# A change to a kernel

A Trainium2 kernel in Tile for eight cores. Each change is traced through the code before it is run; then its result is given, and at the end why.

## The inputs

From the reference program:

~~~python
kernel_name = 'mk_vit_tower_d1_tok_img512_r4_93eed6'
~~~

The reference program's inputs, by name, type and shape, before any split over the cores:

~~~text
x: bfloat16 [16, 3, 96, 96]
L0_tok_w: bfloat16 [128, 768]
L0_tok_b: bfloat16 [128]
L0_attn_w_q_u: bfloat16 [128, 512]
L0_attn_w_k_u: bfloat16 [128, 512]
L0_attn_w_v_u: bfloat16 [128, 512]
L0_attn_w_q_c: bfloat16 [128, 512]
L0_attn_w_k_c: bfloat16 [128, 512]
L0_attn_w_v_c: bfloat16 [128, 512]
L0_attn_w_out: bfloat16 [512, 128]
L0_ffn_Wg: bfloat16 [128, 8]
L0_ffn_W1: bfloat16 [8, 128, 512]
L0_ffn_b1: bfloat16 [8, 512]
L0_ffn_W2: bfloat16 [8, 512, 128]
L0_ffn_b2: bfloat16 [8, 128]
~~~

## The kernel

This version passes the check below.

~~~python
import concourse.bass as bass
from concourse import mybir
BF = mybir.dt.bfloat16
F32 = mybir.dt.float32
U32 = mybir.dt.uint32
ACT = mybir.ActivationFunctionType
ALU = mybir.AluOpType
AX = mybir.AxisListType
NEG = -1.0e30
EPS = 1e-5
EPS_HI = 0.0179443359375
EPS_LO = -5.5789947509765625e-05
def input_shard_spec():
    return {"x": (("core_a", "core_b", "hbm"), None, None, None)}
def kernel(tc, ins, outs):
    nc = tc.nc
    with (
        tc.sbuf_pool(name="sb", bufs=1) as sb,
        tc.psum_pool(name="ps", bufs=1) as ps,
        tc.manual_schedule(),
    ):
        _body(tc, nc, ins, outs, sb, ps)
def _body(tc, nc, ins, outs, sb, ps):
    x = ins["x"]
    out = outs[0]
    PE, DVE, AC, PL, SP = nc.tensor, nc.vector, nc.scalar, nc.gpsimd, nc.sync
    def f2(t):
        return t.rearrange("p a b -> p (a b)")
    def S(name, shape, dt=BF):
        return sb.tile(shape, dt, name=name)
    def P(name, shape, bank, dt=F32):
        return ps.tile(shape, dt, name=name, offset=bank * 2048)
    def mm(o, l, r, start, stop):
        PE.matmul(o, l, r, start=start, stop=stop, skip_group_check=True)
    w_sb = S("w_sb", [128, 784])
    x_sb = S("x_sb", [64, 12, 96])
    SP.dma_start(out=w_sb[:, 0:768], in_=ins["L0_tok_w"][:, :])
    xv = x[:, :, :, :].rearrange("b c (hp ph) w -> c b ph hp w", ph=16)
    ones1 = S("ones1", [128, 128])
    DVE.memset(ones1[:], 1.0)
    DVE.memset(x_sb[32:64].rearrange("p a b -> p (a b)").bitcast(U32), 0x3F803F80)
    def load_x(e, c, b):
        e.dma_start(out=x_sb[16 * c:16 * c + 16, 6 * b:6 * b + 6, :], in_=xv[c, b])
    load_x(AC, 0, 0)
    load_x(SP, 1, 0)
    load_x(AC, 2, 0)
    load_x(SP, 1, 1)
    load_x(AC, 2, 1)
    AC.preload_act_table_set("natural_log_exp_and_others")
    wts = {}
    for nme in ["k_u", "q_u", "v_u", "q_c", "k_c", "v_c"]:
        wts[nme] = S("w" + nme, [128, 512])
        SP.dma_start(out=wts[nme][:], in_=ins["L0_attn_w_" + nme][:, :])
    wo = S("wo", [128, 4, 128])
    SP.dma_start(out=wo[:], in_=ins["L0_attn_w_out"][:, :].rearrange("(c p) e -> p c e", p=128))
    w1 = S("w1", [128, 8, 512])
    w2 = S("w2", [128, 32, 128])
    w1v = ins["L0_ffn_W1"][:, :, :].rearrange("e d f -> d e f")
    w2v = ins["L0_ffn_W2"][:, :, :].rearrange("e (fb f) d -> f (e fb) d", f=128)
    for hlf in range(2):
        SP.dma_start(out=w1[:, 4 * hlf:4 * hlf + 4, :], in_=w1v[:, 4 * hlf:4 * hlf + 4, :])
    for hlf in range(2):
        SP.dma_start(out=w2[:, 16 * hlf:16 * hlf + 16, :], in_=w2v[:, 16 * hlf:16 * hlf + 16, :])
    ident = S("ident", [128, 128])
    cmat = S("cmat", [128, 129])
    onesm = S("onesm", [128, 128])
    zero1 = S("zero1", [128, 1])
    maskc = S("maskc", [128, 4, 36])
    masks = S("masks", [128, 4, 36])
    maska = S("maska", [128, 36])
    maskr = S("maskr", [128, 36])
    a_bd = S("a_bd", [128, 8, 128])
    p_bd = S("p_bd", [128, 8, 72])
    vT = S("vT", [128, 4, 2, 64])
    sq = S("sq", [128, 2, 64])
    b1t = S("b1t", [128, 128])
    b2t = S("b2t", [128, 128])
    two72 = S("two72", [128, 72])
    sel = S("sel", [128, 32, 144])
    epst = S("epst", [128, 1], F32)
    wg = S("wg", [128, 8])
    mhalf = S("mhalf", [72, 1], F32)
    PL.memset(mhalf[:], -0.5)
    DVE.memset(zero1[:], 0.0)
    DVE.memset(w_sb[:, 768:784], 0.0)
    DVE.memset(cmat[:, 128:129], 1.0 / 128)
    DVE.memset(epst[:], EPS)
    DVE.memset(onesm[:], 1.0 / 128)
    DVE.memset(sq[:], 0.0)
    PL.affine_select(
        out=ident[:], in_=ones1[:], pattern=[[-1, 128]], compare_op=ALU.is_equal,
        fill=0.0, base=0, channel_multiplier=1,
    )
    PL.dma_start(out=w_sb[:, 768:769], in_=ins["L0_tok_b"][:].unsqueeze(1))
    load_x(PL, 0, 1)
    DVE.tensor_scalar(cmat[:, 0:128], ident[:], 1.0 / 128, None, ALU.subtract)
    mrs = S("mrs", [128, 72])
    epsr = S("epsr", [128, 1])
    DVE.memset(mrs[:], 0.0)
    DVE.memset(epsr[:], 0.0)
    DVE.memset(epsr[0:1], EPS_HI)
    DVE.memset(epsr[32:33], EPS_LO)
    DVE.memset(a_bd[:], 0.0)
    DVE.memset(p_bd[:], 0.0)
    DVE.memset(vT[:], 0.0)
    for im in range(2):
        sl = slice(64 * im, 64 * im + 64)
        PL.affine_select(
            out=masks[sl], in_=zero1[sl].unsqueeze(1).broadcast_to([64, 4, 36]),
            pattern=[[0, 4], [-1, 36]], compare_op=ALU.is_gt, fill=NEG, base=0, channel_multiplier=1,
        )
    for im in range(2):
        sl = slice(64 * im, 64 * im + 64)
        PL.affine_select(
            out=maska[sl], in_=ones1[sl, 0:36], pattern=[[1, 36]], compare_op=ALU.is_ge,
            fill=0.0, base=0, channel_multiplier=-1,
        )
    for im in range(2):
        sl = slice(64 * im, 64 * im + 64)
        PL.affine_select(
            out=maskc[sl], in_=zero1[sl].unsqueeze(1).broadcast_to([64, 4, 36]),
            pattern=[[0, 4], [-1, 36]], compare_op=ALU.is_ge, fill=NEG, base=0, channel_multiplier=1,
        )
    PL.memset(b1t[:], 0.0)
    PL.memset(b2t[:], 0.0)
    PL.memset(two72[:], 2.0)
    PL.dma_start(out=wg[:], in_=ins["L0_ffn_Wg"][:, :])
    PL.dma_start(out=b1t[0:32, :], in_=ins["L0_ffn_b1"][:, :].rearrange("e (fb f) -> (e fb) f", f=128))
    PL.dma_start(out=b2t[0:8, :], in_=ins["L0_ffn_b2"][:, :])
    ndum = [0]
    def warm(n, bank):
        dm = P(f"dm{ndum[0]}", [128, 128], bank)
        ndum[0] += 1
        for _ in range(n):
            mm(dm[:], ones1[:], ones1[:], True, True)
    warm(20, 7)
    wT = S("wT", [64, 16, 129])
    wview = w_sb[:, :].rearrange("e (m q) -> e q m", q=16)
    qord = list(range(2, 16)) + [0, 1]
    g0 = 0
    for g, gn in enumerate([3, 3, 3, 3, 2, 2]):
        qs = qord[g0:g0 + gn]
        g0 += gn
        pw = P(f"pwT{g}", [64, 3, 129], g)
        for j, q in enumerate(qs):
            mm(pw[0:49, j, :], wview[:, q], cmat[:], True, True)
        dst = wT[0:49, qs[0]:qs[0] + len(qs), :]
        if g % 2 == 0:
            DVE.tensor_copy(dst, pw[0:49, 0:len(qs)])
        else:
            AC.copy(dst, pw[0:49, 0:len(qs)])
    xq = x_sb[:, :, :].rearrange("p bh (wp q) -> p q (bh wp)", q=16)
    hT = P("hT", [128, 72], 6)
    for i, q in enumerate(qord):
        mm(hT[:], wT[0:49, q, 0:128], xq[0:49, q], i == 0, i == 15)
    hc = S("hc", [128, 72])
    sqv = sq[:, :, 0:36]
    AC.activation(sqv, hT[:].rearrange("p (a b) -> p a b", a=2), ACT.Square)
    DVE.tensor_copy(hc[:], hT[:])
    hlo = S("hlo", [128, 72])
    DVE.tensor_tensor(hlo[:], hT[:], hc[:], ALU.subtract)
    warm(7, 7)
    pj = {}
    def proj(nme, bank):
        pt = P("p" + nme, [128, 4, 72], bank)
        for blk in range(4):
            mm(pt[:, blk, :], wts[nme][:, 128 * blk:128 * blk + 128], hc[:], True, True)
        pj[nme] = pt
    varp = P("varp", [128, 73], 4)
    mm(varp[:, 0:72], onesm[:], sqv, True, True)
    mm(varp[:, 72:73], sq[:].rearrange("p a b -> p (a b)"), onesm[:, 0:1], True, True)
    proj("k_u", 0)
    proj("q_u", 2)
    proj("v_u", 1)
    proj("q_c", 5)
    proj("k_c", 6)
    lnv = S("lnv", [128, 73], F32)
    rst = S("rst", [128, 73], F32)
    AC.activation(lnv[:], varp[:], ACT.Ln, bias=epst[:])
    AC.activation(rst[:], lnv[:], ACT.Exp, scale=-0.5)
    rcol = rst[:, 72:73]
    qk = {n: S("s" + n, [128, 4, 72]) for n in ["k_u", "q_u", "v_u", "q_c", "k_c"]}
    rb = rst[:, 0:72].unsqueeze(1).broadcast_to([128, 4, 72])
    DVE.tensor_scalar(qk["k_u"][:], pj["k_u"][:], 1.0 / 16, None, ALU.mult)
    DVE.tensor_tensor(qk["q_u"][:], pj["q_u"][:], rb, ALU.mult)
    AC.copy(qk["v_u"][:], pj["v_u"][:])
    AC.preload_act_table_set("exp_and_others")
    PL.tensor_scalar(maskr[:], maska[:], rcol, None, ALU.mult)
    wos = S("wos", [128, 4], F32)
    womn = S("womn", [128, 4])
    wt64 = S("wt64", [128, 4, 64], F32)
    wt32 = S("wt32", [128, 4, 32], F32)
    PL.tensor_tensor(wt64[:], wo[:, :, 0:64], wo[:, :, 64:128], ALU.add)
    PL.tensor_tensor(wt32[:], wt64[:, :, 0:32], wt64[:, :, 32:64], ALU.add)
    PL.tensor_copy(sel[:], ident[:, 0:32].unsqueeze(2).broadcast_to([128, 32, 144]))
    DVE.tensor_tensor(qk["q_c"][:], pj["q_c"][:], rb, ALU.mult)
    DVE.tensor_tensor(qk["k_c"][:], pj["k_c"][:], rb, ALU.mult)
    wgc = S("wgc", [128, 8])
    wgp = P("wgp", [128, 8], 3)
    mm(wgp[:], cmat[:, 0:128], wg[:], True, True)
    DVE.tensor_copy(wgc[:], wgp[:])
    def scores(p, hp, lname, rname, start):
        for hh in range(4):
            for im in range(2):
                mm(
                    p[64 * im:64 * im + 36, 36 * hh:36 * hh + 36],
                    qk[lname][64 * hp:64 * hp + 64, hh, 36 * im:36 * im + 36],
                    qk[rname][64 * hp:64 * hp + 64, hh, 36 * im:36 * im + 36],
                    start, True,
                )
    sg = P("sg", [128, 2, 512], 0)
    for hp in range(2):
        mm(sg[:, hp, 0:144], ident[:], f2(masks[:]), True, False)
    for hp in range(2):
        scores(sg[:, hp, :], hp, "k_u", "q_u", False)
    aps = []
    for hp, bank in ((0, 2), (1, 4)):
        a = P(f"ap{hp}", [128, 144], bank)
        scores(a, hp, "v_u", "q_c", True)
        aps.append(a)
    th = S("th", [128, 2, 4, 36])
    for hp in range(2):
        AC.activation(f2(th[:, hp]), sg[:, hp, 0:144], ACT.Tanh, scale=rcol)
    for hp in range(2):
        for im in range(2):
            sl = slice(64 * im, 64 * im + 36)
            DVE.tensor_tensor(
                a_bd[sl, 4 * hp:4 * hp + 4, 64 * im:64 * im + 36],
                aps[hp][sl].rearrange("p (b c) -> p b c", b=4),
                maskr[sl].unsqueeze(1).broadcast_to([36, 4, 36]),
                ALU.mult,
            )
    wog = S("wog", [128, 4, 9])
    DVE.tensor_reduce(wos[:], wt32[:], AX.X, ALU.add)
    DVE.tensor_scalar(womn[:], wos[:], -1.0 / 128, None, ALU.mult)
    DVE.tensor_scalar(wog[:, :, 8], wos[:], 1.0 / 128, None, ALU.mult)
    scp = []
    def causal(hp, bank):
        p = P(f"sc{hp}", [128, 144], bank)
        scp.append(p)
        mm(p[:], ident[:], f2(maskc[:]), True, False)
        scores(p, hp, "q_c", "k_c", False)
    causal(0, 6)
    wotp = P("wotp", [128, 4, 128], 7)
    for hh in range(4):
        mm(wotp[:, hh, :], wo[:, hh, :], ident[:], True, True)
    proj("v_c", 3)
    sus = []
    for hp, bank in ((0, 5), (1, 4)):
        su = P(f"su{hp}", [128, 4, 36], bank)
        for hh in range(4):
            mm(su[:, hh, :], a_bd[:, 4 * hp + hh, :], ones1[:, 0:36], True, False)
            mm(su[:, hh, :], a_bd[:, 4 * hp + hh, :], th[:, hp, hh, :], False, True)
        sus.append(su)
    causal(1, 2)
    t2 = S("t2", [128, 2, 144], F32)
    for hp in range(2):
        AC.activation(t2[:, hp], f2(sus[hp][:]), ACT.Tanh, scale=1.0 / 32)
    AC.copy(vT[:, :, :, 0:36], pj["v_c"][:].rearrange("p a (b c) -> p a b c", b=2))
    woT = S("woT", [128, 4, 128])
    AC.copy(woT[:], wotp[:])
    warm(4, 1)
    vw = S("vw", [128, 8, 128])
    vwps = []
    def vhead(hp, hh):
        return vT[64 * hp:64 * hp + 64, hh].rearrange("p a b -> p (a b)")
    def vout(hp):
        vwp = P(f"vwp{hp}", [128, 4, 128], hp)
        vwps.append(vwp)
        for hh in range(4):
            sl = slice(64 * hp, 64 * hp + 64)
            mm(vwp[:, hh, :], vhead(hp, hh), wo[sl, hh, :], True, False)
            mm(vwp[:, hh, :], vhead(hp, hh), womn[sl, hh:hh + 1].broadcast_to([64, 128]), False, True)
    vout(0)
    misc = P("misc", [128, 104], 4)
    for hh in range(4):
        mm(misc[:, 8 * hh:8 * hh + 8], woT[:, hh, :], wgc[:], True, True)
    for i, q in enumerate(qord):
        mm(misc[0:1, 32:104], wT[0:49, q, 128:129], xq[0:49, q], i == 0, i == 15)
    vout(1)
    AC.copy(wog[:, :, 0:8], misc[:, 0:32].rearrange("p (a b) -> p a b", b=8))
    vwg = S("vwg", [128, 8, 9])
    vgps = []
    for hp, bank in ((0, 6), (1, 5)):
        vgp = P(f"vgp{hp}", [128, 4, 9], bank)
        vgps.append(vgp)
        for hh in range(4):
            mm(vgp[:, hh, :], vhead(hp, hh), wog[64 * hp:64 * hp + 64, hh, :], True, True)
    u = S("u", [128, 2, 144], F32)
    z = S("z", [128, 2, 144], F32)
    m = S("m", [128, 2, 4], F32)
    d = S("d", [128, 2, 4, 36], F32)
    pe = S("pe", [128, 2, 4, 36])
    sm = S("sm", [128, 2, 4], F32)
    rs = S("rs", [128, 2, 4], F32)
    pn = S("pn", [128, 2, 4, 36])
    zv = [z[:, hp].rearrange("p (h k) -> p h k", k=36) for hp in range(2)]
    for hp in range(2):
        DVE.scalar_tensor_tensor(u[:, hp], t2[:, hp], 1.0, f2(sus[hp][:]), ALU.add, ALU.mult)
    for hp in range(2):
        DVE.scalar_tensor_tensor(z[:, hp], u[:, hp], -0.25, scp[hp][:], ALU.mult, ALU.add)
    for hp in range(2):
        DVE.tensor_reduce(m[:, hp], zv[hp], AX.X, ALU.max)
    for hp in range(2):
        DVE.tensor_tensor(d[:, hp], zv[hp], m[:, hp].unsqueeze(2).broadcast_to([128, 4, 36]), ALU.subtract)
        AC.activation(pe[:, hp], d[:, hp], ACT.Exp, scale=0.125)
    AC.copy(mrs[0:1], misc[0:1, 32:104])
    for hp in range(2):
        AC.activation(vw[:, 4 * hp:4 * hp + 4], vwps[hp][:], ACT.Copy, scale=rcol)
    for hp in range(2):
        DVE.tensor_reduce(sm[:, hp], pe[:, hp], AX.X, ALU.add)
    for hp in range(2):
        DVE.reciprocal(rs[:, hp], sm[:, hp])
    for hp in range(2):
        DVE.tensor_tensor(pn[:, hp], pe[:, hp], rs[:, hp].unsqueeze(2).broadcast_to([128, 4, 36]), ALU.mult)
    for hp in range(2):
        DVE.tensor_scalar(vwg[:, 4 * hp:4 * hp + 4], vgps[hp][:], rcol, None, ALU.mult)
    warm(14, 7)
    for hp in range(2):
        h4 = slice(4 * hp, 4 * hp + 4)
        ptps = [P(f"ptp{hp}{im}", [128, 4, 36], ((4, 3), (2, 6))[hp][im]) for im in range(2)]
        for im in range(2):
            for hh in range(4):
                mm(ptps[im][64 * im:64 * im + 36, hh, :], pn[:, hp, hh, :],
                   ident[:, 64 * im:64 * im + 36], True, True)
        DVE.tensor_copy(p_bd[0:36, h4, 0:36], ptps[0][0:36])
        AC.copy(p_bd[64:100, h4, 36:72], ptps[1][64:100])
    acc = P("acc", [72, 129], 7)
    mm(acc[:, 128:129], two72[:], epsr[:], True, True)
    mm(acc[:, 0:128], hc[:], ident[:], True, False)
    mm(acc[:, 0:128], hlo[:], ident[:], False, False)
    for h in range(8):
        mm(acc[:, 0:128], p_bd[:, h, :], vw[:, h, :], False, h == 7)
    lg = P("lg", [72, 8], 0)
    mm(lg[:], hc[:], wgc[:], True, False)
    for h in range(8):
        mm(lg[:], p_bd[:, h, :], vwg[:, h, 0:8], False, h == 7)
    groups = [(1, 1, 3), (2, 2, 3), (4, 2, 3), (6, 1, 3), (1, 1, 3), (2, 2, 3), (4, 1, 3), (5, 1, 2)]
    b0s = [sum(nb * per for _, nb, per in groups[:i]) for i in range(len(groups))]
    fps = {}
    def bias(gi):
        bank, nb, per = groups[gi]
        fps[gi] = P(f"f{gi}", [128, nb, 512], bank)
        for k in range(nb):
            s0 = b0s[gi] + k * per
            mm(fps[gi][:, k, 0:144 * per], b1t[:], f2(sel[:, s0:s0 + per, :]), True, False)
    ss = S("ss", [72, 1], F32)
    sq2 = S("sq2", [72, 129])
    rs2 = S("rs2", [72, 1], F32)
    h2s = S("h2s", [72, 128])
    mx8 = S("mx8", [72, 8], F32)
    df = S("df", [72, 1], F32)
    tr = S("tr", [72, 1], F32)
    ih = S("ih", [72, 72])
    irs = S("irs", [72, 72])
    dg = S("dg", [72, 72])
    h2n = S("h2n", [72, 128])
    xT = S("xT", [128, 2, 72])
    AC.activation(sq2[:], acc[:], ACT.Square, scale=128 ** -0.5, accum_out=ss[:])
    PL.tensor_tensor(rs2[:], ss[:], mhalf[:], ALU.pow)
    for gi in range(4):
        bias(gi)
    DVE.max(mx8[:], lg[:])
    DVE.tensor_scalar(df[:], mx8[:, 0:1], mx8[:, 1:2], 0.5, ALU.subtract, ALU.mult)
    DVE.tensor_copy(h2s[:], acc[:, 0:128])
    DVE.tensor_scalar(h2n[:], h2s[:], -1.0, None, ALU.mult)
    AC.activation(tr[:], df[:], ACT.Tanh, scale=rs2[:])
    AC.preload_act_table_set("gelu_and_others")
    DVE.tensor_scalar(ih[:], ident[0:72, 0:72], rs2[:], 0.5, ALU.mult, ALU.mult)
    DVE.tensor_scalar(irs[:], ident[0:72, 0:72], rs2[:], None, ALU.mult)
    DVE.scalar_tensor_tensor(dg[:], ih[:], tr[:], ih[:], ALU.mult, ALU.add)
    xTp = P("xTp", [128, 2, 72], 0)
    mm(xTp[:, 1], h2s[:], irs[:], True, False)
    mm(xTp[:, 1], h2n[:], dg[:], False, True)
    mm(xTp[:, 0], h2s[:], dg[:], True, True)
    DVE.tensor_copy(xT[:], xTp[:])
    def ffn1(gi):
        bank, nb, per = groups[gi]
        for j in range(nb * per):
            blk = b0s[gi] + j
            mm(fps[gi][:, j // per, 144 * (j % per):144 * (j % per) + 144],
               w1[:, blk // 4, 128 * (blk % 4):128 * (blk % 4) + 128], f2(xT[:]), False, True)
    gs = {}
    gs = {}
    def gelu(gi):
        bank, nb, per = groups[gi]
        n = nb * per
        g = S(f"g{gi}", [128, n, 144])
        AC.activation(g[:].rearrange("p (a b) c -> p a (b c)", a=nb), fps[gi][:, :, 0:144 * per], ACT.Gelu)
        if gi == 7:
            gs[gi] = g
            return
        gs[gi] = S(f"gs{gi}", [128, n, 72])
        DVE.tensor_tensor(gs[gi][:], g[:, :, 0:72], g[:, :, 72:144], ALU.add)
    accT = P("accT", [128, 72], 0)
    def ffn2(gi):
        bank, nb, per = groups[gi]
        n = nb * per
        for j in range(n):
            blk = b0s[gi] + j
            if gi < 6:
                mm(accT[:], w2[:, blk, :], gs[gi][:, j, :], blk == 0, blk == b0s[6] - 1)
            elif gi < 7:
                mm(acc[:, 0:128], gs[gi][:, j, :], w2[:, blk, :], False, False)
            else:
                for i in range(2):
                    mm(acc[:, 0:128], gs[gi][:, j, 72 * i:72 * i + 72], w2[:, blk, :], False, blk == 31 and i == 1)
    def up(gi):
        if gi > 3:
            bias(gi)
        ffn1(gi)
    for gi in range(4):
        up(gi)
        gelu(gi)
    for h in range(8):
        mm(acc[:, 0:128], p_bd[:, h, :], vwg[:, h, 8:9].broadcast_to([128, 128]), False, False)
    mm(acc[:, 0:128], mrs[:], ones1[:], False, False)
    mm(acc[:, 0:128], two72[:], b2t[:], False, False)
    ffn2(0)
    up(4)
    gelu(4)
    up(5)
    gelu(5)
    ffn2(1)
    up(6)
    ffn2(2)
    up(7)
    ffn2(3)
    ffn2(4)
    ffn2(5)
    accS = S("accS", [128, 72])
    DVE.tensor_copy(accS[:], accT[:])
    gelu(6)
    gelu(7)
    mm(acc[:, 0:128], accS[:], ident[:], False, False)
    ffn2(6)
    ffn2(7)
    ob = S("ob", [72, 128])
    DVE.tensor_copy(ob[:], acc[:, 0:128])
    every = S("every", [36, 8, 256])
    with tc.collective(replica_groups=[list(range(8))], shared_outs=[every[:]], sems=1) as cc:
        (recv,) = cc.sems
        inc = cc.remote_dma_broadcast_einops(
            every[:], ob[:], remote_sem=recv, repeat="R (q two) f -> S q R (two f)", sizes={"two": 2}
        )
        cc.wait_inc(recv, inc, acquire=[every[:]])
    SP.dma_start(out=out[:, :, :].flatten().rearrange("(r q f) -> q r f", r=8, q=36), in_=every[:])
~~~

## The check

Each version is built for the chip and then run in the instruction-level simulator with its race detector on. The run must end, and the outputs must be finite and agree with the reference within bounds. A version can fail by a data race, a semaphore race, a deadlock, NaN or inf, wrong values, a read of memory that it has not written, or a refusal by the build. The simulator fills memory that was never written with NaN and refuses most reads of bytes that still belong to an earlier tile. Tile gives a tile its slot at its first write; tiles of one tag take their slots in the order in which the code first writes them, while other ready work may be reordered; a deadlock over slots is found when the kernel is built.

## Change 1, to the kernel above

~~~diff
--- before.py
+++ after.py
@@ -272,20 +272,15 @@
             mm(vwp[:, hh, :], vhead(hp, hh), wo[sl, hh, :], True, False)
             mm(vwp[:, hh, :], vhead(hp, hh), womn[sl, hh:hh + 1].broadcast_to([64, 128]), False, True)
     vout(0)
-    misc = P("misc", [128, 104], 4)
+    wgq = P("wgq", [128, 4, 8], 4)
     for hh in range(4):
-        mm(misc[:, 8 * hh:8 * hh + 8], woT[:, hh, :], wgc[:], True, True)
+        mm(wgq[:, hh, :], woT[:, hh, :], wgc[:], True, True)
+    vout(1)
+    mrp = P("mrp", [1, 72], 3)
     for i, q in enumerate(qord):
-        mm(misc[0:1, 32:104], wT[0:49, q, 128:129], xq[0:49, q], i == 0, i == 15)
-    vout(1)
-    AC.copy(wog[:, :, 0:8], misc[:, 0:32].rearrange("p (a b) -> p a b", b=8))
+        mm(mrp[:], wT[0:49, q, 128:129], xq[0:49, q], i == 0, i == 15)
+    AC.activation(vw[:, 0:4], vwps[0][:], ACT.Copy, scale=rcol)
     vwg = S("vwg", [128, 8, 9])
-    vgps = []
-    for hp, bank in ((0, 6), (1, 5)):
-        vgp = P(f"vgp{hp}", [128, 4, 9], bank)
-        vgps.append(vgp)
-        for hh in range(4):
-            mm(vgp[:, hh, :], vhead(hp, hh), wog[64 * hp:64 * hp + 64, hh, :], True, True)
     u = S("u", [128, 2, 144], F32)
     z = S("z", [128, 2, 144], F32)
     m = S("m", [128, 2, 4], F32)
@@ -304,9 +299,16 @@
     for hp in range(2):
         DVE.tensor_tensor(d[:, hp], zv[hp], m[:, hp].unsqueeze(2).broadcast_to([128, 4, 36]), ALU.subtract)
         AC.activation(pe[:, hp], d[:, hp], ACT.Exp, scale=0.125)
-    AC.copy(mrs[0:1], misc[0:1, 32:104])
-    for hp in range(2):
-        AC.activation(vw[:, 4 * hp:4 * hp + 4], vwps[hp][:], ACT.Copy, scale=rcol)
+    DVE.tensor_copy(wog[:, :, 0:8], wgq[:])
+    vgps = []
+    for hp, bank in ((0, 6), (1, 5)):
+        vgp = P(f"vgp{hp}", [128, 4, 9], bank)
+        vgps.append(vgp)
+        for hh in range(4):
+            mm(vgp[:, hh, :], vhead(hp, hh), wog[64 * hp:64 * hp + 64, hh, :], True, True)
+    AC.preload_act_table_set("gelu_and_others")
+    AC.activation(vw[:, 4:8], vwps[1][:], ACT.Copy, scale=rcol)
+    AC.copy(mrs[0:1], mrp[:])
     for hp in range(2):
         DVE.tensor_reduce(sm[:, hp], pe[:, hp], AX.X, ALU.add)
     for hp in range(2):
@@ -315,7 +317,7 @@
         DVE.tensor_tensor(pn[:, hp], pe[:, hp], rs[:, hp].unsqueeze(2).broadcast_to([128, 4, 36]), ALU.mult)
     for hp in range(2):
         DVE.tensor_scalar(vwg[:, 4 * hp:4 * hp + 4], vgps[hp][:], rcol, None, ALU.mult)
-    warm(14, 7)
+    warm(9, 7)
     for hp in range(2):
         h4 = slice(4 * hp, 4 * hp + 4)
         ptps = [P(f"ptp{hp}{im}", [128, 4, 36], ((4, 3), (2, 6))[hp][im]) for im in range(2)]
@@ -365,9 +367,8 @@
     DVE.tensor_copy(h2s[:], acc[:, 0:128])
     DVE.tensor_scalar(h2n[:], h2s[:], -1.0, None, ALU.mult)
     AC.activation(tr[:], df[:], ACT.Tanh, scale=rs2[:])
-    AC.preload_act_table_set("gelu_and_others")
     DVE.tensor_scalar(ih[:], ident[0:72, 0:72], rs2[:], 0.5, ALU.mult, ALU.mult)
-    DVE.tensor_scalar(irs[:], ident[0:72, 0:72], rs2[:], None, ALU.mult)
+    PL.tensor_scalar(irs[:], ident[0:72, 0:72], rs2[:], None, ALU.mult)
     DVE.scalar_tensor_tensor(dg[:], ih[:], tr[:], ih[:], ALU.mult, ALU.add)
     xTp = P("xTp", [128, 2, 72], 0)
     mm(xTp[:, 1], h2s[:], irs[:], True, False)
~~~

### Trace

1. The diff, hunk by hunk.
- Hunk 1: `misc` [128,104] in bank 4 is split into `wgq` [128,4,8] in bank 4 and `mrp` [1,72] in bank 3. The 16 row-mean matmuls move behind `vout(1)`. `AC.copy(wog...)` leaves, `AC.activation(vw[:, 0:4], vwps[0]...)` enters, and the `vgp` loop leaves.
- Hunk 2: after the exps come `DVE.tensor_copy(wog[:, :, 0:8], wgq[:])`, the `vgp` loop (banks 6, 5), a gelu table preload, `vw[:, 4:8]` and `AC.copy(mrs[0:1], mrp[:])`.
- Hunk 3: `warm(14, 7)` becomes `warm(9, 7)`.
- Hunk 4: the later gelu preload is removed; `irs` moves from DVE to PL.

2. Bank 3, the new tenant. Earlier tenants are `pwT3`, `wgp`, and then `pv_c` from `proj("v_c", 3)`: 4*72*4 = 1152 bytes. Its reader is `AC.copy(vT[:, :, :, 0:36], pj["v_c"][:]...)`, which precedes the `mrp` writes in the code. Does `mrp` overwrite `pv_c` too early? The tiles have fixed offsets, so `mrp` at its first write overlaps `pv_c`, and Tile tracks the release over all accessors: the PE write waits for the AC copy. In PE order, `vout(0)` already needs `vT`, which that copy writes. No cycle: the AC copy needs only `proj("v_c")`, which is earlier on PE.

3. The next tenant of bank 3 is `ptp01`, from `((4, 3), (2, 6))[0][1]`. It is written after `AC.copy(mrs[0:1], mrp[:])` in the code. Its matmul must wait for that copy. The copy needs the `mrp` matmuls, earlier on PE. `ptp01` writes partitions 64:100 only, but its tile covers the bank, so the release of `mrp` gates it. Closed by the position of the copy before the `ptps` loop.

4. Bank 4: `pwT4`, `varp`, `ap1`, `su1`, then `wgq`, then `ptp00`. Here the order matters. `su1` is read by `AC.activation(t2[:, hp], f2(sus[hp][:]), ...)` and also by `DVE.scalar_tensor_tensor(u[:, hp], t2[:, hp], 1.0, f2(sus[hp][:]), ...)`. The `u` instruction stands after the `wgq` matmuls in the code. Does `wgq` overwrite `su1` before `u` reads it? In the old code `misc` took bank 4 at the same place with `su1` still to be read, so the same overlap existed: `misc` was [128,104] at byte 0 and `su1` at byte 0, 576 bytes. A release of `su1` depends on all its accessors, the later DVE read included, so the slot is given to the newcomer only after `u[:,1]`. The PE thus waits at `wgq` for DVE's `u[:,1]`.

5. Does that wait make a cycle? `u[:,1]` on DVE needs `t2` from AC and `su1` from PE, both earlier than `wgq`. DVE instructions before `u` are `womn`, `wog[:, :, 8]` and so on; none depends on `wgq`. In the new code `wgq`'s reader `DVE.tensor_copy(wog...)` stands after the `u`, `z`, `m` and `d` instructions on DVE. All of these precede it and none needs a PE result after `wgq`: `z` reads `scp[0]` (bank 6) and `scp[1]` (bank 2), written by `causal` earlier. So DVE runs u, z, m, d, then the copy. No cycle.

6. The old arrangement, for comparison of bank 6 and 5: old `vgp0` in bank 6 came in the code before `z[:,0]` read `scp[0]` in bank 6, and `vgp1` in bank 5 before `u[:,0]` read `su0`. In the new version `vgp0` is written after `z` and `vgp1` after `u` in code order. That is a plain write-after-read, ordered by the tile's release. `vgp` needs `wog` from the DVE copy, itself later on DVE than `z`. The order gets simpler.

7. `AC.activation(vw[:, 0:4], vwps[0][:], ACT.Copy, scale=rcol)`: `vwp0` in bank 0, written by `vout(0)` after `sg` was read by the Tanh. On AC it now stands before the exps. It waits for PE `vout(0)`, which needs `vT` (AC, earlier). `rcol` is `rst[:, 72:73]`, fp32 [128,1], written long before. `vwp1` in bank 1: its copy stands after the exps; `lg` later takes bank 0 and group 0 (`f0`) bank 1, both after these reads. Does AC block on `vout(1)`? PE reaches it after `wgq`, which waits for DVE `u[:,1]`, needing AC `t2`, earlier on AC. The exps on AC need DVE `d`. No cycle.

8. Within bank 4, `wgq` matmuls run four groups with start=True at disjoint columns, each a single matmul. By the Trainium skill's PSUM page the flag clears bits, not data, so the four results stand. `mrp` now accumulates alone in bank 3 with i == 0 as start: one 16-step group with no intruder. Previously it shared bank 4 with finished single matmuls. `mrp` output has M=1: lhsT is `wT[0:49, q, 128:129]`, rhs `xq[0:49, q]` [49,72], output [1,72]. Shapes agree.

9. `DVE.tensor_copy(wog[:, :, 0:8], wgq[:])`: [128,4,8] into strided bf16 SBUF, same shape. Column 8 is written by the earlier `DVE.tensor_scalar(wog[:, :, 8], ...)`. The `vgp` matmuls read `wog[64*hp:64*hp+64, hh, :]`, [64,9], after both. `woT` and `wgc` are written before `wgq`.

10. `AC.copy(mrs[0:1], mrp[:])`: [1,72] PSUM to bf16 row 0, partition 0 on both sides. The other rows come from `DVE.memset(mrs[:], 0.0)`. Reader is the late matmul with `mrs[:]`.

11. Table sets. After the preload of gelu the AC instructions are Copy, `p_bd` copies, `ACT.Square`, `ACT.Tanh` on `df`, then Gelu. Does the gelu set hold Tanh? The Trainium skill's ScalarE page says an absent function gives a wrong result without a fault, but that a load is normally put before every activation that needs one; it lists Tanh in the exp and sigmoid sets and does not spell out gelu's full content. If Tanh is missing, the cost is an inserted load, not values. The exps precede the preload in code order on AC, and under `manual_schedule` that order is kept. The simulator evaluates the function named. Remaining doubt: a builder check on a preloaded set, not printed.

12. `PL.tensor_scalar(irs[:], ident[0:72, 0:72], rs2[:], None, ALU.mult)`: SBUF in and out, the scalar `rs2` is [72,1] fp32 in SBUF, written by PL's `pow`. The same form with a pointer scalar is `maskr` on PL. `rs2` to `irs` is Pool after Pool, same partitions, each core its own sixteen, and Tile adds any wait. No PSUM. The reader is `mm(xTp[:, 1], h2s[:], irs[:], True, False)`.

13. `warm(9, 7)`: `dm` in bank 7 follows `wotp`, read by `AC.copy(woT...)`; then `acc`. Only the count drops. Names continue through `ndum`.

14. Banks at `ptps`: `ptp10` bank 2 after `scp[1]`, `ptp11` bank 6 after `vgp0`, read by the DVE `vwg` lines, which precede it. `ptp00` bank 4 after `wgq`, read by the `wog` copy. Closed by code order.

15. Weighing. No certain fault was found. The riskiest access is `mrp` in bank 3 between `pv_c` and `ptp01`; it is closed by `AC.copy(vT...)` before and `AC.copy(mrs[0:1], mrp[:])` ahead of the `ptps` loop. The residual doubt is the early gelu preload ahead of Tanh. The forecast is a pass.

Verdict before the run: it passes the check (chance of passing: 85 in 100).

### Result

The version passed the check.

## Why change 1 passed

A near version read memory that it had not written, or went out of bounds:

~~~text
concourse.bass_interp.WorkerFailure: Worker process crashed during simulation: 1 (exit code 1), 2 (exit code 1), 3 (exit code 1), 4 (exit code 1), 5 (exit code 1), 6 (exit code 1), 7 (exit code 1), 8 (exit code 1)
Worker 1 raised RuntimeError: Attempt to read data for sbuf tensor wog_372 (id: 55) accessed memory that's partially uninitialized
(The other workers' errors are in this exception's `raised`, and on stderr.)
~~~

From that version to this one:

~~~diff
--- before.py
+++ after.py
@@ -282,10 +282,4 @@
     AC.activation(vw[:, 0:4], vwps[0][:], ACT.Copy, scale=rcol)
     vwg = S("vwg", [128, 8, 9])
-    vgps = []
-    for hp, bank in ((0, 6), (1, 5)):
-        vgp = P(f"vgp{hp}", [128, 4, 9], bank)
-        vgps.append(vgp)
-        for hh in range(4):
-            mm(vgp[:, hh, :], vhead(hp, hh), wog[64 * hp:64 * hp + 64, hh, :], True, True)
     u = S("u", [128, 2, 144], F32)
     z = S("z", [128, 2, 144], F32)
@@ -307,4 +301,10 @@
         AC.activation(pe[:, hp], d[:, hp], ACT.Exp, scale=0.125)
     DVE.tensor_copy(wog[:, :, 0:8], wgq[:])
+    vgps = []
+    for hp, bank in ((0, 6), (1, 5)):
+        vgp = P(f"vgp{hp}", [128, 4, 9], bank)
+        vgps.append(vgp)
+        for hh in range(4):
+            mm(vgp[:, hh, :], vhead(hp, hh), wog[64 * hp:64 * hp + 64, hh, :], True, True)
     AC.preload_act_table_set("gelu_and_others")
     AC.activation(vw[:, 4:8], vwps[1][:], ACT.Copy, scale=rcol)
~~~

The place most easily broken is the gate input `wog`. The change removes `AC.copy(wog[:, :, 0:8], misc...)` and fills columns 0:8 with `DVE.tensor_copy(wog[:, :, 0:8], wgq[:])`, which now stands after the `u`, `z`, `m` and `d` instructions. Each `vgp` matmul reads all nine columns through `wog[64 * hp:64 * hp + 64, hh, :]`. The passing version puts the `vgps` loop directly below that copy, so the dependency is a read after a write and the PE waits for it.

The near version kept the loop above the copy. There the read is traced before the write, so the most that dependency tracking can order is the copy after the matmuls, and nothing fills columns 0:8 first. Column 8 was already written by `DVE.tensor_scalar(wog[:, :, 8], ...)`, which fits the message: `wog_372` "partially uninitialized". The message names the tensor but not the reader; the `vgp` matmuls are the only readers of `wog` in the code, so the read is theirs.

The deciding rule, that dependencies follow the order in which the code issues the accesses, comes from the code's order together with the message. In the kernel before the change the AC copy stood above the loop and protected it.

The trace in hindsight. The forecast was right. Step 9 decided it: it names the writers of `wog[:, :, 0:8]` and of column 8 and has the `vgp` matmuls read "after both". Step 6 adds that `vgp` needs the copy, itself later on DVE than `z`. The recount agrees: `pv_c` 4*72*4 = 1152 bytes, `su1` 576 bytes, and the banks of `wgq` (4), `mrp` (3) and `vgp` (6, 5).

Step 15 ranked `mrp` in bank 3 as riskiest, whereas the near run shows `wog` was the tighter place. The pass settles, for the simulator, the doubt in step 11 about the early gelu preload ahead of Tanh; on a chip it is not run.

To carry over. When a copy that fills part of a tile moves to another engine and further down the code, check that every read of the whole tile still stands below it, including columns filled by a separate instruction.
